# A change to a kernel

A Trainium2 kernel in raw Bass. Each change is traced through the code before it is run; then its result is given, and at the end why.

## The inputs

From the reference program:

~~~python
kernel_name = 'mk_lm_tower_d1_tok_ids1024_r4_de65ca'
~~~

The reference program's inputs, by name, type and shape:

~~~text
x: int32 [128, 128]
L0_tok_weight: float32 [32000, 256]
L0_attn_W_qkv: float32 [256, 768]
L0_attn_qn_w: float32 [256]
L0_attn_kn_w: float32 [256]
L0_attn_W_out: float32 [256, 256]
L0_attn_b_out: float32 [256]
L0_ffn_w_gate: int32 [768, 256]
L0_ffn_w_up: int32 [768, 256]
L0_ffn_w_down: int32 [256, 768]
~~~

## The kernel

This version passes the check below. Parts that the changes do not touch are left out, as marked.

~~~python
from contextlib import ExitStack
import concourse.bass as bass
from concourse import mybir
ALU = mybir.AluOpType
ACT = mybir.ActivationFunctionType
F32 = mybir.dt.float32
F16 = mybir.dt.float16
BF16 = mybir.dt.bfloat16
I32 = mybir.dt.int32
U32 = mybir.dt.uint32
AX_X = mybir.AxisListType.X
P = 128
TILES = 2
BLOCK = 32
HEAD = 16
W_SCALE = 32.0
MAX_VAL = 448.0
MIN_POW = 2.0 ** -6
TO_ULP = 1.5 * 2.0 ** 20
EXPONENT = 0x7F800000
INT8 = 127.0
EPS_LN = 1e-5
EPS_RMS = 1e-6
EPS_DEN = 1e-6
class Group:
    def __init__(self, pair, offset):
        self.pair, self.offset = pair, offset
    def plus(self, n):
        return Group(self.pair, self.offset + n)
    @property
    def slot(self):
        return self.offset % 2
    @property
    def first(self):
        return isinstance(self.pair, int) and self.offset == 0
    def past(self, n):
        return not isinstance(self.pair, int) or self.offset >= n
    def count(self, per, done=0):
        return self.pair * (2 * per) + (self.offset * per + done)
    def slot_count(self, per, done=0):
        return self.pair * per + (self.offset // 2 * per + done)
def lm_tower(nc, tokens, table, w_qkv, qn_w, kn_w, norm_cols, w_out, b_out, w_gate, w_up, w_down, out):
    N, B = tokens.shape
    VOCAB, D = table.shape
    HID = w_gate.shape[1]
    NG = B // TILES
    C = D // P
    J = HID // P
    NB = TILES * D // BLOCK
    HC = P // HEAD
    TOK = TILES * P
    HB = 3
    KVW = P + HC
    assert J % HB == 0 and N == P and D == 256 and TILES == 2 and B % TILES == 0 and HID % P == 0
    ctx = ExitStack()
    with ctx:
        def sb(name, shape, dt):
            return ctx.enter_context(nc.sbuf_tensor(name, shape, dt))
        def ps(name, shape):
            return ctx.enter_context(nc.psum_tensor(name, shape, F32))
        def sem(name):
            return ctx.enter_context(nc.semaphore(name))
# ... lines 63 to 85 left out
        minus_half = sb("minus_half", [P, TILES], F32)
        plus_half = sb("plus_half", [P, TILES], F32)
        eps_ln = sb("eps_ln", [P, TILES], F32)
        eps_k = sb("eps_k", [P, TILES], F32)
        idx_now = sb("idx_now", [P, 2, TILES], I32)
        raw = sb("raw", [P, 2, TILES * D], F32)
        amax = sb("amax", [P, NB], F32)
        scale = sb("scale", [P, NB], F32)
        inv_scale = sb("inv_scale", [P, NB], F32)
        xs = sb("xs", [P, TILES * D], F32)
        pow2 = sb("pow2", [P, TILES * D], F32)
        magic = sb("magic", [P, TILES * D], F32)
        shifted = sb("shifted", [P, TILES * D], F32)
        grid = sb("grid", [P, TILES * D], F32)
        h0 = sb("h0", [P, 2, TILES * D], F32)
        stats1 = sb("stats1", [P, TILES, 6], F32)
        mv1 = sb("mv1", [P, TILES, 2], F32)
        var1 = sb("var1", [P, TILES], F32)
        rstd1 = sb("rstd1", [P, TILES], F32)
        xn = sb("xn", [P, TILES * D], F32)
        x_parts = sb("x_parts", [P, 2, C, TILES, P], F16)
        x_t = sb("x_t", [P, 2 * C * TILES, P], F16)
        sq_junk = sb("sq_junk", [P, TILES, D], F32)
        k_ssq = sb("k_ssq", [P, TILES], F32)
        k_var = sb("k_var", [P, TILES], F32)
        k_relu = sb("k_relu", [P, TILES, D], F32)
        v_aug = sb("v_aug", [P, TILES, C, P + 1], F32)
        q_relu = sb("q_relu", [P, C, TOK], F32)
        q_sq = sb("q_sq", [P, C, TOK], F32)
        q_sum = sb("q_sum", [P, TOK], F32)
# ... lines 116 to 123 left out
        h0_bias = sb("h0_bias", [P, TILES * D], F32)
        h1 = sb("h1", [P, 2, TILES * D], F32)
        stats2 = sb("stats2", [P, TILES, 6], F32)
        mv2 = sb("mv2", [P, TILES, 2], F32)
# ... lines 128 to 135 left out
        hid_l = sb("hid_l", [P, J, TOK], F16)
        result = sb("result", [P, 2, TILES * D], F32)
        ps_k = [ps(f"ps_k{t}", [P, 2 * D]) for t in range(TILES)]
        ps_q = ps("ps_q", [P, 2 * D])
        ps_p = ps("ps_p", [P, 2 * D])
        ps_s = ps("ps_s", [P, 2 * D])
        ps_g = [ps(f"ps_g{b}", [P, 2, TOK]) for b in range(2)]
        ps_d = ps("ps_d", [P, TILES, D])
        ps_kv = [ps_s, ps_k[0]]
        ps_o = [ps_s, ps_k[1]]
# ... lines 146 to 151 left out
        SET_POOL = 8
# ... lines 153 to 164 left out
        amax_done = sem("amax_done")
        scale_done = sem("scale_done")
        inv_done = sem("inv_done")
        xs_done = sem("xs_done")
        pow2_done = sem("pow2_done")
        magic_done = sem("magic_done")
        shifted_done = sem("shifted_done")
        grid_done = sem("grid_done")
        h0_done = sem("h0_done")
        stats1_done = sem("stats1_done")
        mv1_done = sem("mv1_done")
        var1_done = sem("var1_done")
        rstd1_done = sem("rstd1_done")
        bias_done = sem("bias_done")
        xn_done = sem("xn_done")
        xt_landed = sem("xt_landed")
        xh_done = sem("xh_done")
        xl_done = sem("xl_done")
        kvp_done = sem("kvp_done")
        q_done = sem("q_done")
        ssq_done = sem("ssq_done")
        kr_done = sem("kr_done")
        kvar_done = sem("kvar_done")
        beta_done = sem("beta_done")
        v_done = sem("v_done")
        qr_done = sem("qr_done")
        qsq_done = sem("qsq_done")
        qsum_done = sem("qsum_done")
        qss_done = sem("qss_done")
        qvar_done = sem("qvar_done")
        qeps_done = sem("qeps_done")
        kvps_done = sem("kvps_done")
# ... lines 197 to 218 left out
        hl_done = sem("hl_done")
        down_done = sem("down_done")
        res_done = sem("res_done")
        stored = [sem(f"stored_{s}") for s in range(2)]
        out_v = out.rearrange("(g t p) d -> g p t d", t=TILES, p=P)
        def parts(ap):
            v = ap.rearrange("p (n c t) e -> p n c (t e)", n=2, c=C)
            return v[:, 0], v[:, 1]
        def by_chunk(ap):
            return ap.rearrange("p (t c e) -> p c t e", t=TILES, c=C)
        def chunks(ap):
            return ap.rearrange("p (c e) -> p c e", c=C)
        blocks = lambda ap: ap.rearrange("p (b e) -> p b e", e=BLOCK)
        def spread(ap):
            return ap.unsqueeze(2).to_broadcast([P, NB, BLOCK])
        FIRST_LOOP, LAST_LOOP = 4, NG - 5
        PAIRS = (LAST_LOOP - FIRST_LOOP + 1) // 2
        def run(eng, step):
            for g in range(-4, FIRST_LOOP):
                step(Group(0, g), True, g >= -3, g >= -2, g >= -1, g >= 0, g >= 1, g >= 2)
            with eng.Fori(0, PAIRS) as pair:
                for o in range(2):
                    step(Group(pair, FIRST_LOOP + o), True, True, True, True, True, True, True)
            for g in range(FIRST_LOOP + 2 * PAIRS, NG + 2):
                step(Group(0, g), g + 4 < NG, g + 3 < NG, g + 2 < NG, g + 1 < NG, g < NG, g - 1 < NG, True)
        block = ctx.enter_context(nc.Block())
        @block.sync
        def _(sp):
# ... lines 247 to 258 left out
            def transpose(dst, src, landed):
                sp.sem_inc(transposing, 1)
                sp.dma_start_transpose(dst, src[:, :, :, :, :].rearrange("p n c t e -> p (n c t e)")
                                       ).then_inc(landed, 16)
            def step(g, load, quant, norm, attn, proj, ffn, tail):
                q, a, f, c = g.plus(2), g.plus(1), g, g.plus(-2)
                if norm:
                    sp.wait_ge(xl_done, q.count(1, 1))
                    transpose(x_t[:, :, :], x_parts, xt_landed)
                if tail:
                    sp.wait_ge(res_done, c.count(1, 1))
                    row = c.count(1)
                    src = result[:, c.slot, :].rearrange("p (t d) -> p t d", t=TILES)
                    if isinstance(row, int):
                        dst = out_v[row]
                    else:
                        dst = out_v[bass.ds(row, 1)].rearrange("g p t d -> (g p) t d")
                    sp.dma_start(dst, src).then_inc(stored[c.slot], 16)
                if attn:
                    sp.wait_ge(ol_done, a.count(TILES, TILES))
                    transpose(o_t[:, :, :], o_parts, ot_landed)
                if proj:
                    sp.wait_ge(yl_done, f.count(TILES, TILES))
                    transpose(y_t[:, f.slot], y_parts, yt_landed)
            run(sp, step)
            for s in range(2):
                sp.wait_ge(stored[s], 16 * (NG // 2))
        @block.gpsimd
        def _(pool):
            pool.memset(heads[:, :, :], 1.0).then_inc(set_pool, 1)
            pool.memset(ones_col[:, :], 1.0).then_inc(set_pool, 1)
            pool.memset(minus_half[:, :], -0.5).then_inc(set_pool, 1)
            pool.memset(plus_half[:, :], 0.5).then_inc(set_pool, 1)
            pool.memset(eps_ln[:, :], EPS_LN).then_inc(set_pool, 1)
            pool.memset(eps_k[:, :], EPS_RMS * W_SCALE ** 2).then_inc(set_pool, 1)
            pool.wait_ge(set_pool, 6)
            pool.affine_select(out=heads[:, :, :], in_=heads[:, :, :], compare_op=ALU.is_ge, fill=0.0,
                               base=0, pattern=[[-HEAD, HC], [0, HEAD]], channel_multiplier=1).then_inc(set_pool, 1)
            pool.wait_ge(set_pool, 7)
            pool.affine_select(out=heads[:, :, :], in_=heads[:, :, :], compare_op=ALU.is_ge, fill=0.0,
                               base=HEAD - 1, pattern=[[HEAD, HC], [0, HEAD]], channel_multiplier=-1).then_inc(set_pool, 1)
            pool.wait_ge(idx_landed, 16)
            def step(g, load, quant, norm, attn, proj, ffn, tail):
                m, n, q, a, f, b, c = (g.plus(i) for i in (4, 3, 2, 1, 0, -1, -2))
                def low_part(fg, j):
                    pool.wait_ge(hh_done, fg.count(J, j + 1))
                    pool.tensor_tensor(hid_l[:, j, :], hid[:, j % HB, :], hid_h[:, j, :],
                                       ALU.subtract).then_inc(hl_done, 1)
                def gather(t):
                    pool.indirect_dma_start(
                        raw[:, m.slot, t * D:(t + 1) * D], None, table,
                        bass.IndirectOffsetOnAxis(ap=idx_now[:, m.slot, t:t + 1].bitcast(U32), axis=0),
                    ).then_inc(rows_landed[m.slot][t], 16)
                if tail:
                    low_part(c, 4)
                if norm:
                    pool.wait_ge(grid_done, q.count(1, 1))
                    if q.past(2):
                        pool.wait_ge(bias_done, q.count(1, -1))
                    pool.tensor_tensor(blocks(h0[:, q.slot, :]), blocks(grid[:, :]), spread(scale[:, :]),
                                       ALU.mult).then_inc(h0_done, 1)
                if load:
                    cols = m.count(TILES)
                    if isinstance(cols, int):
                        src = idx_all[:, cols:cols + TILES]
                    else:
                        src = idx_all[:, bass.ds(cols, TILES)]
                    for t in range(TILES):
                        if m.past(2):
                            pool.wait_ge(rows_landed[m.slot][t], m.slot_count(16))
                    pool.tensor_copy(idx_now[:, m.slot, :], src).then_inc(idx_staged, 1)
                if tail:
                    low_part(c, 5)
                if norm:
                    pool.wait_ge(mv1_done, q.count(TILES, TILES))
                    pool.tensor_tensor(var1[:, :], mv1[:, :, 1], eps_ln[:, :], ALU.add).then_inc(var1_done, 1)
                    pool.wait_ge(var1_done, q.count(1, 1))
                    if q.past(1):
                        pool.wait_ge(xn_done, q.count(TILES))
                    pool.tensor_tensor(rstd1[:, :], var1[:, :], minus_half[:, :], ALU.pow).then_inc(rstd1_done, 1)
                if load:
                    pool.wait_ge(idx_staged, m.count(1, 1))
                    if m.past(2):
                        pool.wait_ge(xs_done, m.count(1, -1))
                if attn:
                    pool.wait_ge(ssq_done, a.count(TILES, TILES))
                    pool.tensor_tensor(k_var[:, :], k_ssq[:, :], eps_k[:, :], ALU.add).then_inc(kvar_done, 1)
                    pool.wait_ge(kvar_done, a.count(1, 1))
                    if a.past(1):
                        pool.wait_ge(kvps_done, a.count(TILES))
                    pool.tensor_tensor(v_aug[:, :, :, P], k_var[:, :].unsqueeze(2).to_broadcast([P, TILES, C]),
                                       minus_half[:, 0:1].unsqueeze(2).to_broadcast([P, TILES, C]),
                                       ALU.pow).then_inc(beta_done, 1)
                if quant:
                    pool.wait_ge(inv_done, n.count(1, 1))
                    if n.past(1):
                        pool.wait_ge(pow2_done, n.count(1))
                        pool.wait_ge(shifted_done, n.count(1))
                    pool.tensor_tensor(blocks(xs[:, :]), blocks(raw[:, n.slot, :]), spread(inv_scale[:, :]),
                                       ALU.mult).then_inc(xs_done, 1)
                if load:
                    gather(0)
                if quant:
                    pool.wait_ge(magic_done, n.count(1, 1))
                    pool.tensor_tensor(shifted[:, :], xs[:, :], magic[:, :], ALU.add).then_inc(shifted_done, 1)
                if attn:
                    pool.wait_ge(qvar_done, a.count(1, 1))
                    if a.past(1):
                        pool.wait_ge(den_done, a.count(TILES))
                    pool.tensor_tensor(q_eps[:, :], q_var[:, :], plus_half[:, :], ALU.pow).then_inc(qeps_done, 1)
                if load:
                    gather(1)
                if proj:
                    pool.wait_ge(mv2_done, f.count(TILES, TILES))
                    pool.tensor_tensor(var2[:, :], mv2[:, :, 1], eps_ln[:, :], ALU.add).then_inc(var2_done, 1)
                    pool.wait_ge(var2_done, f.count(1, 1))
                    if f.past(1):
                        pool.wait_ge(yn_done, f.count(TILES))
                    pool.tensor_tensor(rstd2[:, :], var2[:, :], minus_half[:, :], ALU.pow).then_inc(rstd2_done, 1)
                if ffn:
                    low_part(b, 0)
                if quant:
                    pool.wait_ge(shifted_done, n.count(1, 1))
                    if n.past(1):
                        pool.wait_ge(h0_done, n.count(1))
                    pool.tensor_tensor(grid[:, :], shifted[:, :], magic[:, :], ALU.subtract).then_inc(grid_done, 1)
                if ffn:
                    low_part(b, 1)
                    low_part(b, 2)
                    low_part(b, 3)
            run(pool, step)
        @block.scalar
        def _(act):
            for c in range(C):
                act.wait_ge(wqkv_scaled, 2 * c + 2)
                act.activation(wqkv_h[:, c, :], wqkv_f[:, c, :], ACT.Copy).then_inc(wqkv_high, 1)
            act.wait_ge(wout_landed, 16)
            act.activation(wout_h[:, :, :], wout_f[:, :, :], ACT.Copy, scale=W_SCALE).then_inc(wout_high, 1)
            def step(g, load, quant, norm, attn, proj, ffn, tail):
                q, a, f, b, c = (g.plus(i) for i in (2, 1, 0, -1, -2))
                def k_square(t):
                    act.wait_ge(kvp_done, a.count(TILES, t + 1))
                    act.activation(sq_junk[:, t, :], ps_k[t][:, 0:D], ACT.Square, scale=D ** -0.5,
                                   accum_out=k_ssq[:, t:t + 1]).then_inc(ssq_done, 1)
                def k_relu_tile(t):
                    if a.past(1):
                        act.wait_ge(kvps_done, a.count(TILES, t + 1 - TILES))
                    act.activation(k_relu[:, t, :], ps_k[t][:, 0:D], ACT.Relu).then_inc(kr_done, 1)
                def v_tile(t):
                    act.wait_ge(beta_done, a.count(1, 1))
                    act.activation(v_aug[:, t, :, 0:P], ps_k[t][:, D:2 * D].rearrange("p (c e) -> p c e", c=C),
                                   ACT.Copy, scale=v_aug[:, t, 0, P:P + 1]).then_inc(v_done, 1)
                def hidden(j):
                    act.wait_ge(gu_done, b.count(J, j + 1))
                    if b.past(1) or j >= 2:
                        act.wait_ge(hid_done, b.count(J, j + 1 - 2))
                    act.activation(sg[:, j % 2, :], ps_g[j % 2][:, 0, :], ACT.Silu,
                                   scale=1.0 / INT8).then_inc(sg_done, 1)
                def high_part(fg, j):
                    act.wait_ge(hid_done, fg.count(J, j + 1))
                    if fg.past(1):
                        act.wait_ge(down_done, fg.count(J, j + 1 - J))
                    act.activation(hid_h[:, j, :], hid[:, j % HB, :], ACT.Copy).then_inc(hh_done, 1)
                if attn:
                    k_square(0)
                    k_relu_tile(0)
                if tail:
                    high_part(c, 5)
                if attn:
                    k_square(1)
                    k_relu_tile(1)
                if norm:
                    act.wait_ge(xn_done, q.count(TILES, TILES))
                    if q.past(1):
                        act.wait_ge(xt_landed, q.count(16))
                        act.wait_ge(q_done, q.count(1))
                    act.activation(x_parts[:, 0], by_chunk(xn[:, :]), ACT.Copy).then_inc(xh_done, 1)
                if attn:
                    act.wait_ge(q_done, a.count(1, 1))
                    if a.past(1):
                        act.wait_ge(qsum_done, a.count(1))
                    act.activation(q_sq[:, :, :], ps_q[:, :].rearrange("p (c n) -> p c n", c=C),
                                   ACT.Square).then_inc(qsq_done, 1)
                    v_tile(0)
                    v_tile(1)
                    if a.past(1):
                        act.wait_ge(o_done, a.count(TILES))
                    act.activation(q_relu[:, :, :], ps_q[:, :].rearrange("p (c n) -> p c n", c=C),
                                   ACT.Relu).then_inc(qr_done, 1)
                    if a.first:
                        act.wait_ge(ffn_landed, 48)
                        act.activation(gate_w[:, :, :], gate_i[:, :, :], ACT.Copy).then_inc(ffn_w_ready, 1)
                        act.activation(up_w[:, :, :], up_i[:, :, :], ACT.Copy).then_inc(ffn_w_ready, 1)
                        act.activation(down_w[:, :, :], down_i[:, :, :], ACT.Copy).then_inc(ffn_w_ready, 1)
                if attn:
                    if a.past(1):
                        act.wait_ge(ot_landed, a.count(16))
                        act.wait_ge(proj_done, a.count(1))
                    for t in range(TILES):
                        act.wait_ge(on_done, a.count(TILES, t + 1))
                        act.activation(o_parts[:, 0, :, t, :], chunks(on[:, t, :]), ACT.Copy).then_inc(oh_done, 1)
                if ffn:
                    hidden(0)
                    hidden(1)
                    high_part(b, 0)
                if proj:
                    if f.past(1):
# ... lines 466 to 471 left out
                if ffn:
                    high_part(b, 1)
                    hidden(2)
                    high_part(b, 2)
                    hidden(3)
                    high_part(b, 3)
                    hidden(4)
                    high_part(b, 4)
                    hidden(5)
            run(act, step)
        @block.vector
        def _(dve):
            done = [0]
            def chain(ins):
                done[0] += 1
                ins.then_inc(set_dve, 1)
                dve.wait_ge(set_dve, done[0])
            dve.wait_ge(small_landed, 64)
            chain(dve.tensor_scalar(sign_row[:, :, :], norm_row[:, :, :], 0.0, 2.0 * W_SCALE, ALU.is_ge, ALU.mult))
            chain(dve.tensor_scalar(sign_row[:, :, :], sign_row[:, :, :], -W_SCALE, None, ALU.add))
            chain(dve.tensor_tensor(norm_abs[:, :], norm_col[:, 0, :], norm_col[:, 1, :], ALU.mult))
            chain(dve.tensor_scalar(norm_neg[:, :], norm_abs[:, :], -1.0, None, ALU.mult))
            chain(dve.tensor_tensor(norm_abs[:, :], norm_abs[:, :], norm_neg[:, :], ALU.max))
            def scale_wqkv(c):
                dve.wait_ge(wqkv_landed, 16)
                dve.tensor_tensor(wqkv_f[:, c, 0:2 * D], wqkv_f[:, c, 0:2 * D],
                                  sign_row[:, :, :].rearrange("p a d -> p (a d)"), ALU.mult).then_inc(wqkv_scaled, 1)
                dve.tensor_scalar(wqkv_f[:, c, 2 * D:3 * D], wqkv_f[:, c, 2 * D:3 * D], W_SCALE, None,
                                  ALU.mult).then_inc(wqkv_scaled, 1)
            def low_weights():
                for c in range(C):
                    dve.wait_ge(wqkv_high, c + 1)
                    dve.tensor_tensor(wqkv_l[:, c, :], wqkv_f[:, c, :], wqkv_h[:, c, :],
                                      ALU.subtract).then_inc(wqkv_low, 1)
                dve.wait_ge(wout_high, 1)
                dve.scalar_tensor_tensor(wout_l[:, :, :], wout_f[:, :, :], W_SCALE, wout_h[:, :, :],
                                         ALU.mult, ALU.subtract).then_inc(wout_low, 1)
            def masks():
                dve.wait_ge(set_pool, SET_POOL)
                for c in range(C):
                    dve.tensor_scalar(kv_mask[:, c, :], heads[:, :, :].rearrange("p h e -> p (h e)"),
                                      norm_abs[:, c:c + 1], None, ALU.mult).then_inc(masks_ready, 1)
                    dve.tensor_scalar(sum_mask[:, c, :], heads[:, :, 0], norm_abs[:, c:c + 1], None,
                                      ALU.mult).then_inc(masks_ready, 1)
            def step(g, load, quant, norm, attn, proj, ffn, tail):
                n, q, a, f, b, c = (g.plus(i) for i in (3, 2, 1, 0, -1, -2))
                def hidden(fg, j):
                    dve.wait_ge(sg_done, fg.count(J, j + 1))
                    if fg.past(1) or j >= HB:
                        dve.wait_ge(hl_done, fg.count(J, j + 1 - HB))
                    dve.scalar_tensor_tensor(hid[:, j % HB, :], ps_g[j % 2][:, 1, :], 0.5 / INT8, sg[:, j % 2, :],
                                             ALU.mult, ALU.mult).then_inc(hid_done, 1)
                def kv_out(t):
                    if a.first and t == 0:
                        dve.wait_ge(masks_ready, 2 * C)
                    dve.wait_ge(kvps_done, a.count(TILES, t + 1))
                    if a.past(1):
                        dve.wait_ge(o_done, a.count(TILES, t + 1 - TILES))
                    src = ps_kv[t][:, 0:C * (P + 1)].rearrange("p (c e) -> p c e", c=C)
                    dve.tensor_tensor(kv[:, t, :, 0:P], src[:, :, 0:P], kv_mask[:, :, :], ALU.mult).then_inc(kv_done, 1)
                    dve.tensor_tensor(kv[:, t, :, P:KVW], src[:, :, P:P + 1].to_broadcast([P, C, HC]),
                                      sum_mask[:, :, :], ALU.mult).then_inc(kv_done, 1)
                def normaliser(t):
                    dve.wait_ge(o_done, a.count(TILES, t + 1))
                    src = ps_o[t][:, 0:C * KVW].rearrange("p (c e) -> p c e", c=C)
                    dve.tensor_scalar(den[:, t, :, :], src[:, :, P:KVW], q_eps[:, t:t + 1], None,
                                      ALU.add).then_inc(den_done, 1)
                def inverse(t):
                    dve.wait_ge(den_done, a.count(TILES, t + 1))
                    dve.reciprocal(rec[:, t, :, :], den[:, t, :, :]).then_inc(rec_done, 1)
                def normalise(t):
                    if a.past(1):
                        dve.wait_ge(ol_done, a.count(TILES, t + 1 - TILES))
                    dve.wait_ge(rec_done, a.count(TILES, t + 1))
                    src = ps_o[t][:, 0:C * KVW].rearrange("p (c e) -> p c e", c=C)
                    dve.tensor_tensor(on[:, t, :].rearrange("p (c h e) -> p c h e", c=C, h=HC),
                                      src[:, :, 0:P].rearrange("p c (h e) -> p c h e", h=HC),
                                      rec[:, t, :, :].unsqueeze(3).to_broadcast([P, C, HC, HEAD]),
                                      ALU.mult).then_inc(on_done, 1)
                def attention_low(t):
                    dve.wait_ge(oh_done, a.count(TILES, t + 1))
                    dve.tensor_tensor(o_parts[:, 1, :, t, :], chunks(on[:, t, :]), o_parts[:, 0, :, t, :],
                                      ALU.subtract).then_inc(ol_done, 1)
                if tail:
                    hidden(c, 5)
                if norm:
                    dve.wait_ge(h0_done, q.count(1, 1))
                    for t in range(TILES):
                        dve.bn_stats(stats1[:, t, :], h0[:, q.slot, t * D:(t + 1) * D]).then_inc(stats1_done, 1)
                    dve.wait_ge(stats1_done, q.count(TILES, TILES))
                    dve.sem_inc(seen, 1)
                    for t in range(TILES):
                        dve.bn_aggr(mv1[:, t, :], stats1[:, t, :]).then_inc(mv1_done, 1)
                    if q.first:
                        masks()
                if quant:
                    for t in range(TILES):
                        dve.wait_ge(rows_landed[n.slot][t], n.slot_count(16, 16))
                    dve.tensor_reduce(amax[:, :], blocks(raw[:, n.slot, :]), AX_X, ALU.max,
                                      apply_absolute_value=True).then_inc(amax_done, 1)
                if quant:
                    dve.wait_ge(amax_done, n.count(1, 1))
                    if n.past(1):
                        dve.wait_ge(h0_done, n.count(1))
                    dve.tensor_scalar(scale[:, :], amax[:, :], 1.0 / MAX_VAL, 2.0 ** -126, ALU.mult,
                                      ALU.max).then_inc(scale_done, 1)
                if norm:
                    dve.wait_ge(rstd1_done, q.count(1, 1))
                    if q.past(1):
                        dve.wait_ge(xh_done, q.count(1))
                        dve.wait_ge(xl_done, q.count(1))
                    for t in range(TILES):
                        dve.tensor_scalar(xn[:, t * D:(t + 1) * D], h0[:, q.slot, t * D:(t + 1) * D],
                                          mv1[:, t, 0:1], rstd1[:, t:t + 1], ALU.subtract,
                                          ALU.mult).then_inc(xn_done, 1)
                if quant:
                    dve.wait_ge(scale_done, n.count(1, 1))
                    if n.past(1):
                        dve.wait_ge(xs_done, n.count(1))
                    dve.reciprocal(inv_scale[:, :], scale[:, :]).then_inc(inv_done, 1)
                    if n.first:
                        scale_wqkv(0)
                if attn:
                    dve.wait_ge(qsq_done, a.count(1, 1))
                    if a.past(1):
                        dve.wait_ge(qss_done, a.count(1))
                    dve.tensor_tensor(q_sum[:, :], q_sq[:, 0, :], q_sq[:, 1, :], ALU.add).then_inc(qsum_done, 1)
                if norm:
                    dve.wait_ge(xh_done, q.count(1, 1))
                    dve.tensor_tensor(x_parts[:, 1], by_chunk(xn[:, :]), x_parts[:, 0], ALU.subtract).then_inc(xl_done, 1)
                if tail:
                    dve.wait_ge(down_done, c.count(J, J))
                    if c.past(2):
                        dve.wait_ge(stored[c.slot], c.slot_count(16))
                    dve.scalar_tensor_tensor(result[:, c.slot, :], ps_d[:, :, :].rearrange("p t d -> p (t d)"),
                                             2.0 / INT8, h1[:, c.slot, :], ALU.mult, ALU.add).then_inc(res_done, 1)
                if quant:
                    dve.wait_ge(xs_done, n.count(1, 1))
                    dve.tensor_scalar(pow2[:, :].bitcast(I32), xs[:, :].bitcast(I32), EXPONENT, None,
                                      ALU.bitwise_and).then_inc(pow2_done, 1)
                    dve.wait_ge(pow2_done, n.count(1, 1))
                    if n.past(1):
                        dve.wait_ge(grid_done, n.count(1))
                    dve.tensor_scalar(magic[:, :], pow2[:, :], MIN_POW, TO_ULP, ALU.max, ALU.mult).then_inc(magic_done, 1)
                    if n.first:
                        scale_wqkv(1)
                        low_weights()
                if proj:
                    dve.wait_ge(proj_done, f.count(1, 1))
                    dve.wait_ge(bias_done, f.count(1, 1))
                    if f.past(2):
                        dve.wait_ge(res_done, f.count(1, -1))
                    dve.scalar_tensor_tensor(h1[:, f.slot, :], ps_p[:, :], W_SCALE ** -2, h0_bias[:, :],
                                             ALU.mult, ALU.add).then_inc(h1_done, 1)
                if attn:
                    kv_out(0)
                    kv_out(1)
                if attn:
                    dve.wait_ge(qss_done, a.count(1, 1))
                    dve.tensor_scalar(q_var[:, :], ps_p[:, 0:TILES], EPS_DEN ** 2 / D,
                                      EPS_DEN ** 2 * EPS_RMS * W_SCALE ** 2, ALU.mult, ALU.add).then_inc(qvar_done, 1)
                if attn:
                    dve.wait_ge(h0_done, a.count(1, 1))
                    if a.past(1):
                        dve.wait_ge(h1_done, a.count(1))
                    dve.tensor_tensor(h0_bias[:, :].rearrange("p (t d) -> p t d", t=TILES),
                                      h0[:, a.slot, :].rearrange("p (t d) -> p t d", t=TILES),
                                      bias_row[:, :].unsqueeze(1).to_broadcast([P, TILES, D]),
                                      ALU.add).then_inc(bias_done, 1)
                if proj:
                    dve.wait_ge(h1_done, f.count(1, 1))
                    for t in range(TILES):
                        dve.bn_stats(stats2[:, t, :], h1[:, f.slot, t * D:(t + 1) * D]).then_inc(stats2_done, 1)
                    if f.past(1):
                        dve.wait_ge(var2_done, f.count(1))
                    dve.wait_ge(stats2_done, f.count(TILES, TILES))
                    dve.sem_inc(seen, 1)
                    for t in range(TILES):
                        dve.bn_aggr(mv2[:, t, :], stats2[:, t, :]).then_inc(mv2_done, 1)
                if attn:
                    dve.wait_ge(qeps_done, a.count(1, 1))
                    normaliser(0)
                    inverse(0)
                    normaliser(1)
                    normalise(0)
                    inverse(1)
                    normalise(1)
                if ffn:
                    hidden(b, 0)
                if attn:
                    attention_low(0)
                    attention_low(1)
                if proj:
                    dve.wait_ge(rstd2_done, f.count(1, 1))
                    if f.past(1):
                        dve.wait_ge(yl_done, f.count(TILES))
                    for t in range(TILES):
                        dve.tensor_scalar(yn[:, t * D:(t + 1) * D], h1[:, f.slot, t * D:(t + 1) * D],
                                          mv2[:, t, 0:1], rstd2[:, t:t + 1], ALU.subtract,
                                          ALU.mult).then_inc(yn_done, 1)
                if ffn:
                    hidden(b, 1)
                if proj:
                    for t in range(TILES):
                        dve.wait_ge(yh_done, f.count(TILES, t + 1))
                        dve.tensor_tensor(y_parts[:, 1, :, t, :], chunks(yn[:, t * D:(t + 1) * D]),
                                          y_parts[:, 0, :, t, :], ALU.subtract).then_inc(yl_done, 1)
                if ffn:
                    hidden(b, 2)
# ... lines 681 to 684 left out
        def _(pe):
            pe.wait_ge(set_pool, SET_POOL)
            def high_products(dst, x, w_h, w_l):
                for c in range(C):
                    pe.matmul(dst, *order(x, w_h, c), start=(c == 0), stop=False)
                    pe.matmul(dst, *order(x, w_l, c), start=False, stop=False)
            def low_products(dst, x, w_h):
                for c in range(C):
                    last = pe.matmul(dst, *order(x, w_h, c), start=False, stop=(c == C - 1))
                return last
            def order(x, w, c):
                return (w(c), x(c)) if x(c).shape[1] == TOK else (x(c), w(c))
            def step(g, load, quant, norm, attn, proj, ffn, tail):
                a, f, b, e = g.plus(1), g, g.plus(-1), g.plus(-2)
                def project_kv(t):
# ... lines 700 to 707 left out
                    if t == 0:
                        if a.first:
                            pe.wait_ge(wqkv_low, C)
                        pe.wait_ge(xt_landed, a.count(16, 16))
                    high_products(ps_k[t][:, :], xt[0], w[0], w[1])
                    low_products(ps_k[t][:, :], xt[1], w[0]).then_inc(kvp_done, 1)
                def down(fg, j):
                    pe.wait_ge(hl_done, fg.count(J, j + 1))
                    if j == 0:
                        if fg.past(1):
                            pe.wait_ge(res_done, fg.count(1))
                    for t in range(TILES):
                        for n, part in enumerate((hid_h, hid_l)):
                            last = pe.matmul(ps_d[:, t, :], part[:, j, t * P:(t + 1) * P], down_w[:, j, :],
                                             start=(j == 0 and t == 0 and n == 0),
                                             stop=(j == J - 1 and t == TILES - 1 and n == 1), skip_group_check=True)
                    last.then_inc(down_done, 1)
                def gate_up(j):
                    if b.past(1) or j >= 2:
                        pe.wait_ge(hid_done, b.count(J, j + 1 - 2))
                    if b.first and j == 0:
                        pe.wait_ge(ffn_w_ready, 3)
                    if j == 0:
                        pe.wait_ge(yt_landed, b.count(16, 16))
                    for n, part in enumerate(parts(y_t[:, b.slot])):
                        for m, w in enumerate((gate_w, up_w)):
                            for c in range(C):
# ... lines 735 to 738 left out
                def kv_product(t):
                    pe.wait_ge(v_done, a.count(TILES, t + 1))
                    for c in range(C):
                        last = pe.matmul(ps_kv[t][:, c * (P + 1):(c + 1) * (P + 1)],
                                         k_relu[:, t, c * P:(c + 1) * P], v_aug[:, t, c, :], start=True, stop=True)
                    last.then_inc(kvps_done, 1)
                def attend(t):
                    pe.wait_ge(kv_done, a.count(2 * TILES, 2 * t + 2))
                    if t == 0:
                        pe.wait_ge(qr_done, a.count(1, 1))
                    for c in range(C):
                        last = pe.matmul(ps_o[t][:, c * KVW:(c + 1) * KVW], q_relu[:, c, t * P:(t + 1) * P],
                                         kv[:, t, c, :], start=True, stop=True)
                    last.then_inc(o_done, 1)
                if attn:
                    project_kv(0)
                    project_kv(1)
                if tail:
                    down(e, 4)
                if attn:
                    if a.past(1):
                        pe.wait_ge(qr_done, a.count(1))
# ... lines 761 to 765 left out
                    last.then_inc(q_done, 1)
                if tail:
                    down(e, 5)
                if proj:
                    pe.wait_ge(qvar_done, f.count(1, 1))
                    pe.wait_ge(ot_landed, f.count(16, 16))
                    if f.first:
                        pe.wait_ge(wout_low, 1)
                    w = [lambda c, s=s: s[:, c, :] for s in (wout_h, wout_l)]
# ... lines 775 to 778 left out
                    last.then_inc(proj_done, 1)
                if attn:
                    if a.past(1):
                        pe.wait_ge(on_done, a.count(TILES, 1 - TILES))
                    kv_product(0)
                    kv_product(1)
                if attn:
                    if a.past(1):
                        pe.wait_ge(h1_done, a.count(1))
# ... lines 788 to 806 left out
def kernel(**inputs):
# ... lines 808 to 827 left out
    for name, a in laid_out.items():
        a = np.ascontiguousarray(a)
        arrays[name] = a
        args.append(nc.dram_tensor(name, a.shape, mb.dt.from_np(a.dtype), kind="ExternalInput").ap())
    n, b = laid_out["tokens"].shape
    d = laid_out["table"].shape[1]
    args.append(nc.dram_tensor("out", (b * n, d), mb.dt.float32, kind="ExternalOutput").ap())
# ... lines 835 to 838 left out
~~~

## The check

Each version is built for the chip and then run in the instruction-level simulator with its race detector on. The run must end, and the outputs must be finite and agree with the reference within bounds. A version can fail by a data race, a semaphore race, a deadlock, NaN or inf, wrong values, a read of memory that it has not written, or a refusal by the build. The simulator fills memory that was never written with NaN and refuses most reads of bytes that still belong to an earlier tile. The race detector takes semaphore waits and drains, with what follows from them, as order. Queue order serves between TensorE's matmuls and transposes, except in the row-tile case below; on another engine it does not order a compute instruction's write after an earlier compute instruction's read, whatever the distance. It also counts as data races, when nothing orders them, two engines on one PSUM bank and 32-partition quadrant, reads included; two matmuls from different row tiles of one tiling mode into one bank and quadrant; and two Pool instructions in which different Q7 cores both read or both write the same 16 partitions, the cores being counted from each operand's start partition. A wait on an engine's compute instruction covers its earlier compute instructions. Most reads of SBUF or PSUM bytes last written under another tensor's name are refused, padding included.

## Change 1, to the kernel above

~~~diff
--- before.py
+++ after.py
@@ -311,12 +311,7 @@
                     ).then_inc(rows_landed[m.slot][t], 16)
                 if tail:
                     low_part(c, 4)
-                if norm:
-                    pool.wait_ge(grid_done, q.count(1, 1))
-                    if q.past(2):
-                        pool.wait_ge(bias_done, q.count(1, -1))
-                    pool.tensor_tensor(blocks(h0[:, q.slot, :]), blocks(grid[:, :]), spread(scale[:, :]),
-                                       ALU.mult).then_inc(h0_done, 1)
+                    low_part(c, 5)
                 if load:
                     cols = m.count(TILES)
                     if isinstance(cols, int):
@@ -327,8 +322,6 @@
                         if m.past(2):
                             pool.wait_ge(rows_landed[m.slot][t], m.slot_count(16))
                     pool.tensor_copy(idx_now[:, m.slot, :], src).then_inc(idx_staged, 1)
-                if tail:
-                    low_part(c, 5)
                 if norm:
                     pool.wait_ge(mv1_done, q.count(TILES, TILES))
                     pool.tensor_tensor(var1[:, :], mv1[:, :, 1], eps_ln[:, :], ALU.add).then_inc(var1_done, 1)
@@ -340,15 +333,6 @@
                     pool.wait_ge(idx_staged, m.count(1, 1))
                     if m.past(2):
                         pool.wait_ge(xs_done, m.count(1, -1))
-                if attn:
-                    pool.wait_ge(ssq_done, a.count(TILES, TILES))
-                    pool.tensor_tensor(k_var[:, :], k_ssq[:, :], eps_k[:, :], ALU.add).then_inc(kvar_done, 1)
-                    pool.wait_ge(kvar_done, a.count(1, 1))
-                    if a.past(1):
-                        pool.wait_ge(kvps_done, a.count(TILES))
-                    pool.tensor_tensor(v_aug[:, :, :, P], k_var[:, :].unsqueeze(2).to_broadcast([P, TILES, C]),
-                                       minus_half[:, 0:1].unsqueeze(2).to_broadcast([P, TILES, C]),
-                                       ALU.pow).then_inc(beta_done, 1)
                 if quant:
                     pool.wait_ge(inv_done, n.count(1, 1))
                     if n.past(1):
@@ -356,11 +340,17 @@
                         pool.wait_ge(shifted_done, n.count(1))
                     pool.tensor_tensor(blocks(xs[:, :]), blocks(raw[:, n.slot, :]), spread(inv_scale[:, :]),
                                        ALU.mult).then_inc(xs_done, 1)
+                if attn:
+                    pool.wait_ge(ssq_done, a.count(TILES, TILES))
+                    pool.tensor_tensor(k_var[:, :], k_ssq[:, :], eps_k[:, :], ALU.add).then_inc(kvar_done, 1)
+                    pool.wait_ge(kvar_done, a.count(1, 1))
+                    if a.past(1):
+                        pool.wait_ge(kvps_done, a.count(TILES))
+                    pool.tensor_tensor(v_aug[:, :, :, P], k_var[:, :].unsqueeze(2).to_broadcast([P, TILES, C]),
+                                       minus_half[:, 0:1].unsqueeze(2).to_broadcast([P, TILES, C]),
+                                       ALU.pow).then_inc(beta_done, 1)
                 if load:
                     gather(0)
-                if quant:
-                    pool.wait_ge(magic_done, n.count(1, 1))
-                    pool.tensor_tensor(shifted[:, :], xs[:, :], magic[:, :], ALU.add).then_inc(shifted_done, 1)
                 if attn:
                     pool.wait_ge(qvar_done, a.count(1, 1))
                     if a.past(1):
@@ -368,6 +358,9 @@
                     pool.tensor_tensor(q_eps[:, :], q_var[:, :], plus_half[:, :], ALU.pow).then_inc(qeps_done, 1)
                 if load:
                     gather(1)
+                if quant:
+                    pool.wait_ge(magic_done, n.count(1, 1))
+                    pool.tensor_tensor(shifted[:, :], xs[:, :], magic[:, :], ALU.add).then_inc(shifted_done, 1)
                 if proj:
                     pool.wait_ge(mv2_done, f.count(TILES, TILES))
                     pool.tensor_tensor(var2[:, :], mv2[:, :, 1], eps_ln[:, :], ALU.add).then_inc(var2_done, 1)
@@ -377,13 +370,19 @@
                     pool.tensor_tensor(rstd2[:, :], var2[:, :], minus_half[:, :], ALU.pow).then_inc(rstd2_done, 1)
                 if ffn:
                     low_part(b, 0)
+                    low_part(b, 1)
                 if quant:
                     pool.wait_ge(shifted_done, n.count(1, 1))
                     if n.past(1):
                         pool.wait_ge(h0_done, n.count(1))
                     pool.tensor_tensor(grid[:, :], shifted[:, :], magic[:, :], ALU.subtract).then_inc(grid_done, 1)
+                if quant:
+                    pool.wait_ge(grid_done, n.count(1, 1))
+                    if n.past(2):
+                        pool.wait_ge(bias_done, n.count(1, -1))
+                    pool.tensor_tensor(blocks(h0[:, n.slot, :]), blocks(grid[:, :]), spread(scale[:, :]),
+                                       ALU.mult).then_inc(h0_done, 1)
                 if ffn:
-                    low_part(b, 1)
                     low_part(b, 2)
                     low_part(b, 3)
             run(pool, step)
@@ -419,12 +418,11 @@
                     if fg.past(1):
                         act.wait_ge(down_done, fg.count(J, j + 1 - J))
                     act.activation(hid_h[:, j, :], hid[:, j % HB, :], ACT.Copy).then_inc(hh_done, 1)
+                if tail:
+                    high_part(c, 5)
                 if attn:
                     k_square(0)
                     k_relu_tile(0)
-                if tail:
-                    high_part(c, 5)
-                if attn:
                     k_square(1)
                     k_relu_tile(1)
                 if norm:
@@ -575,15 +573,6 @@
                         dve.wait_ge(h0_done, n.count(1))
                     dve.tensor_scalar(scale[:, :], amax[:, :], 1.0 / MAX_VAL, 2.0 ** -126, ALU.mult,
                                       ALU.max).then_inc(scale_done, 1)
-                if norm:
-                    dve.wait_ge(rstd1_done, q.count(1, 1))
-                    if q.past(1):
-                        dve.wait_ge(xh_done, q.count(1))
-                        dve.wait_ge(xl_done, q.count(1))
-                    for t in range(TILES):
-                        dve.tensor_scalar(xn[:, t * D:(t + 1) * D], h0[:, q.slot, t * D:(t + 1) * D],
-                                          mv1[:, t, 0:1], rstd1[:, t:t + 1], ALU.subtract,
-                                          ALU.mult).then_inc(xn_done, 1)
                 if quant:
                     dve.wait_ge(scale_done, n.count(1, 1))
                     if n.past(1):
@@ -591,20 +580,23 @@
                     dve.reciprocal(inv_scale[:, :], scale[:, :]).then_inc(inv_done, 1)
                     if n.first:
                         scale_wqkv(0)
-                if attn:
-                    dve.wait_ge(qsq_done, a.count(1, 1))
-                    if a.past(1):
-                        dve.wait_ge(qss_done, a.count(1))
-                    dve.tensor_tensor(q_sum[:, :], q_sq[:, 0, :], q_sq[:, 1, :], ALU.add).then_inc(qsum_done, 1)
+                if norm:
+                    dve.wait_ge(rstd1_done, q.count(1, 1))
+                    if q.past(1):
+                        dve.wait_ge(xh_done, q.count(1))
+                        dve.wait_ge(xl_done, q.count(1))
+                    for t in range(TILES):
+                        dve.tensor_scalar(xn[:, t * D:(t + 1) * D], h0[:, q.slot, t * D:(t + 1) * D],
+                                          mv1[:, t, 0:1], rstd1[:, t:t + 1], ALU.subtract,
+                                          ALU.mult).then_inc(xn_done, 1)
                 if norm:
                     dve.wait_ge(xh_done, q.count(1, 1))
                     dve.tensor_tensor(x_parts[:, 1], by_chunk(xn[:, :]), x_parts[:, 0], ALU.subtract).then_inc(xl_done, 1)
-                if tail:
-                    dve.wait_ge(down_done, c.count(J, J))
-                    if c.past(2):
-                        dve.wait_ge(stored[c.slot], c.slot_count(16))
-                    dve.scalar_tensor_tensor(result[:, c.slot, :], ps_d[:, :, :].rearrange("p t d -> p (t d)"),
-                                             2.0 / INT8, h1[:, c.slot, :], ALU.mult, ALU.add).then_inc(res_done, 1)
+                if attn:
+                    dve.wait_ge(qsq_done, a.count(1, 1))
+                    if a.past(1):
+                        dve.wait_ge(qss_done, a.count(1))
+                    dve.tensor_tensor(q_sum[:, :], q_sq[:, 0, :], q_sq[:, 1, :], ALU.add).then_inc(qsum_done, 1)
                 if quant:
                     dve.wait_ge(xs_done, n.count(1, 1))
                     dve.tensor_scalar(pow2[:, :].bitcast(I32), xs[:, :].bitcast(I32), EXPONENT, None,
@@ -638,6 +630,12 @@
                                       h0[:, a.slot, :].rearrange("p (t d) -> p t d", t=TILES),
                                       bias_row[:, :].unsqueeze(1).to_broadcast([P, TILES, D]),
                                       ALU.add).then_inc(bias_done, 1)
+                if tail:
+                    dve.wait_ge(down_done, c.count(J, J))
+                    if c.past(2):
+                        dve.wait_ge(stored[c.slot], c.slot_count(16))
+                    dve.scalar_tensor_tensor(result[:, c.slot, :], ps_d[:, :, :].rearrange("p t d -> p (t d)"),
+                                             2.0 / INT8, h1[:, c.slot, :], ALU.mult, ALU.add).then_inc(res_done, 1)
                 if proj:
                     dve.wait_ge(h1_done, f.count(1, 1))
                     for t in range(TILES):
~~~

### Trace

1. The diff, in order.
 - Pool: the `h0` product leaves the norm block. `low_part(c, 5)` moves up next to `low_part(c, 4)`.
 - Pool: the `k_var`/`beta_done` block moves behind `xs`, and `shifted` moves behind `gather(1)`.
 - Pool: `low_part(b, 1)` moves before `grid`. The `h0` product returns after `grid`, now for n = g+3 (`h0[:, n.slot]`, `grid_done`, `bias_done`, `h0_done`).
 - ACT: `high_part(c, 5)` becomes the first instruction of a step.
 - DVE: `xn` moves after `inv_scale`, and `x_parts[:, 1]` comes before `q_sum`.
 - DVE: the `result`/`res_done` block moves from before `pow2` to after `h0_bias`.

2. Does the early `h0` overwrite live data? At step g it writes slot (g+3)%2, last used by group g+1. The readers of group g+1 are `bn_stats`, `xn` and `h0_bias`, all on DVE. The new wait is `bias_done >= n.count(1, -1)`, which is g+2 and so covers group g+1. At g=-1, n=2 waits for 1, and the bias of a=0 is issued in that same step. DVE's `bn_stats` and `xn` for group g+1 lie earlier on DVE, so the wait covers them as well.

3. Can that same-step wait close a cycle? DVE reaches `h0_bias` after `kv_out` and `q_var`. Those need `beta_done`, `xs_done` and the PE products. Pool issues `xs` and beta before `grid` and `h0`. No DVE wait before the bias names this step's `grid_done` or `h0_done` of n: `scale` and `magic` wait for `n.count(1)`, the earlier groups. The order holds as far as the printed lines go.

4. `scale` and `grid` are read by the `h0` product. The next `scale` write waits `h0_done >= n.count(1)`, and the next `grid` write has the same wait. The product itself waits `grid_done >= n+1`, and `scale` was ordered through `scale_done`, `inv_done` and the `xs` wait. Group count: quant runs for n = 0 to NG-1, so `h0_done` still ends at NG.

5. Pool start of a step: `low_part(c, 5)` waits `hh_done` = 6 of group c. ACT `high_part(c, 5)` is now first and waits `hid_done` from DVE `hidden(c, 5)`, also first in its step. That one needs `hl_done` for j=2, from the step before. No cycle here, and DVE's later `rstd1_done` wait can be met.

6. DVE `xn`, then `x_parts[:, 1]`, before `q_sum`: the wait `xh_done >= q+1` needs ACT past `k_square` and `k_relu`, plus `q_done` of group a. PE gives `q_done` after `down(e, 4)`, which needs `hl_done` of j=4, already issued by Pool. `q_sq` on ACT follows `xh`, matching the new DVE order. Part of the PE query code (761 to 765) is left out; its printed wait is `qr_done >= a.count(1)`, from the previous step.

7. Pool beta after `xs`: `xs` waits `inv_done` of n, and DVE issues `inv_scale` before `xn`, with no need of beta. `shifted` after `q_eps`: `q_eps` needs `qvar_done`, and DVE issues `q_var` after `magic`. DVE's `magic` waits only for `pow2_done` and the earlier `grid_done`. Both finish.

8. The moved `result` block: who waits for `res_done`, and where? In DVE's proj block, unchanged and before `kv_out(0)`, stand `if f.past(2): dve.wait_ge(res_done, f.count(1, -1))` and then the write of `h1[:, f.slot, :]`. The only increment is on `result`, now issued after `h0_bias`, later on the same queue.
 - g=0 and g=1: f.past(2) is false, so nothing waits.
 - g=2: f = Group(0, 2), so `f.count(1, -1)` = 2-1 = 1. c = Group(0, 0), and tail is true for the first time. `res_done` is 0, because no earlier step has a tail. The increment to 1 is this step's own `result`, behind the wait.
 - A middle step g: the wait needs g-1, while earlier steps gave g-2.

9. Could another engine release it? `res_done` is raised nowhere else in the printed code. SP and PE only wait on it. DVE is a strict FIFO, and a wait in its own stream holds everything behind it. The old order put `result` before `pow2`, hence before this wait. The wait guards a real reuse: `result` reads `h1[:, c.slot, :]` and c.slot equals f.slot.

10. What follows at g=2: DVE stops before `kv_out`. PE `attend`, Pool `q_eps` (`qvar_done`) and SP's store (`res_done >= 1`) all stop behind it. Steps -4 to 1 show no race in the printed lines, and the moved operands keep their engines, shapes and memories.

11. Weighing: the `h0` move is covered by `bias_done`, and the other reorderings match their partners. The `res_done` self-wait is met on every schedule, at the first step with a tail. The forecast is a deadlock, with DVE waiting for `res_done >= 1` at g=2 while the only increment lies behind that wait.

Verdict before the run: it deadlocks (chance of passing: 2 in 100).

### Result

The version deadlocked.

~~~text
DeadlockException: Deadlock detected!
simulate(): machine quiescent with 8 timeline(s) still parked — deadlock:
  Core 0: DVE waits for an instruction of its own.
  The program has branches, so an instruction said to be still to come may never run.
  Core 0: DVE is stuck at I-1912 (TensorScalarPtr, kernel.py:616): res_done (Sem177) is 0 and must be >= 1. DVE I-1927 (TensorScalarPtr, kernel.py:637) would add 1, but comes 10 instructions after this wait, on the same engine; 9 more instructions would add to it.
  Core 0: SP is stuck at I-95 (DMACopy, kernel.py:276): res_done (Sem177) is 0 and must be >= 1. DVE I-1927 (TensorScalarPtr, kernel.py:637) would add 1, but comes 10 instructions after I-1912, where DVE is stuck; 9 more instructions would add to it.
  Core 0: PE is stuck at I-3008 (EventSemaphore, just before kernel.py:788): h1_done (Sem162) is 2 and must be >= 3. DVE I-1912 (TensorScalarPtr, kernel.py:616) would add 1, but DVE is stuck at it; 7 more instructions would add to it.
  Core 0: PL is stuck at I-424 (EventSemaphore, just before kernel.py:358): qvar_done (Sem150) is 3 and must be >= 4. DVE I-1922 (TensorScalarPtr, kernel.py:623) would add 1, but comes 7 instructions after I-1912, where DVE is stuck; 6 more instructions would add to it.
  Core 0: ACT is stuck at I-962 (Activation, kernel.py:457): on_done (Sem157) is 6 and must be >= 7. DVE I-1945 (TensorTensor, kernel.py:545) would add 1, but comes 21 instructions after I-1912, where DVE is stuck; 13 more instructions would add to i
~~~

## Trying a fix

Step 8 found it: DVE I-1912 is the `h1` write, held with `res_done` at 0 against 1, and I-1927 is the moved `result`. `result` must precede that wait; placing it directly after `magic` keeps it later than before the change.

~~~diff
--- before.py
+++ after.py
@@ -609,4 +609,10 @@
                         scale_wqkv(1)
                         low_weights()
+                if tail:
+                    dve.wait_ge(down_done, c.count(J, J))
+                    if c.past(2):
+                        dve.wait_ge(stored[c.slot], c.slot_count(16))
+                    dve.scalar_tensor_tensor(result[:, c.slot, :], ps_d[:, :, :].rearrange("p t d -> p (t d)"),
+                                             2.0 / INT8, h1[:, c.slot, :], ALU.mult, ALU.add).then_inc(res_done, 1)
                 if proj:
                     dve.wait_ge(proj_done, f.count(1, 1))
@@ -631,10 +637,4 @@
                                       bias_row[:, :].unsqueeze(1).to_broadcast([P, TILES, D]),
                                       ALU.add).then_inc(bias_done, 1)
-                if tail:
-                    dve.wait_ge(down_done, c.count(J, J))
-                    if c.past(2):
-                        dve.wait_ge(stored[c.slot], c.slot_count(16))
-                    dve.scalar_tensor_tensor(result[:, c.slot, :], ps_d[:, :, :].rearrange("p t d -> p (t d)"),
-                                             2.0 / INT8, h1[:, c.slot, :], ALU.mult, ALU.add).then_inc(res_done, 1)
                 if proj:
                     dve.wait_ge(h1_done, f.count(1, 1))
~~~

At g=2 `result` raises `res_done` to 1 before the `h1` wait. Its own `down_done` wait needs `down(e, 5)`, which needs Pool's opening `low_part(c, 5)` and no later DVE work. The early `h0` product still waits for the same step's `bias_done`, which DVE reaches without this step's `grid_done`. The remaining risk is a race or an unseen wait in the left-out lines; the printed orders favour a pass. Chance of passing: 90 in 100.

The patched version passed the check.

The run confirms that `result` ahead of the `h1` wait ends the deadlock and that the remaining orders pass in the simulator; the patched version was not run on a chip. The patch cures the fault. It gives up only `result`'s place behind the `h1` write, `kv_out`, `q_var` and `h0_bias`. By the printed lines, directly before `pow2`, its place before change 1, would also do. The forecast's claim on `down(e, 5)` rests partly on the left-out PE lines 700 to 707 and 761 to 765, which stand ahead of it in PE's stream.

## Why change 1 failed

A wait cannot be met by a later instruction of its own engine. The rule comes from the code and the message. The Trainium skill's PSUM page calls VectorE's queue strict FIFO, so a chip would hang too (not run). Before the change the tail block stood ahead of `pow2`, so each `result` was issued before the overwrite of the `h1` slot that it reads.

The trace in hindsight. Step 8 decided it, with step 9 ruling out any other increment in the printed code.

Step 10 names `attend` for PE, which does stay behind; the message shows PE parked earlier in the step, at the wait on `h1_done`, where a.count(1) = 3.

The patched version keeps the early `h0` and the Pool, ACT and `xn` reorderings, so the simulator accepts what steps 2 to 7 closed. Step 6 leaned partly on the left-out PE query lines and said so.

To carry over. When a block that increments a semaphore moves later on its engine, list every wait on that semaphore in the same stream and work out, at the first trip where its guard is true and at a middle one, whether the increments that it counts still come before it. A wait on another engine can close the same cycle when an instruction ahead of the moved block depends on it.
